# Regrouping the layer-1 weight-folding pairs over batch steps, an engine split constant for the last feed-forward's transposed-activation copies, and an extra wait in its quantizer

A Trainium2 kernel in raw Bass, reviewed for correctness before it was run.

## The reference

~~~python
import numpy as np
import jax
import jax.numpy as jnp
def _softmax(x, axis=-1):
    return jax.nn.softmax(x, axis=axis)
def _gelu(x):
    return jax.nn.gelu(x, approximate=True)
def _silu(x):
    return jax.nn.silu(x)
def _sigmoid(x):
    return jax.nn.sigmoid(x)
def _layernorm(x, axis=-1, eps=1e-05):
    m = jnp.mean(x, axis=axis, keepdims=True)
    v = jnp.var(x, axis=axis, keepdims=True)
    return (x - m) / jnp.sqrt(v + eps)
def _scatter_add(tgt, idx, src, axis=0):
    return tgt.at[idx].add(src)
def _segment_sum(src, seg, n):
    return jax.ops.segment_sum(src, seg, n)
kernel_name = 'mk_xattn_ffn_d2_seqx_r8_519b75'
def setup_inputs(seed: int=0):
    np.random.seed(seed)
    _w = jnp.asarray
    def _rec_inputs():
        import jax
        import jax.numpy as jnp
        _rk = jax.random.key(seed)
        x = 0.5 + 0.2887 * jax.random.normal(jax.random.fold_in(_rk, 1), (4, 256, 256), jnp.float32)
        _lenS = 256 - jax.random.randint(jax.random.fold_in(_rk, 7), (4,), 0, max(1, 256 // 4) + 1, jnp.int32)
        _lenS2 = 256 - jax.random.randint(jax.random.fold_in(_rk, 8), (4,), 0, max(1, 256 // 4) + 1, jnp.int32)
        _ctx_512P = jax.random.normal(jax.random.fold_in(_rk, 11), (4, 16, 64), jnp.float32)
        _ctx_512c = jax.random.dirichlet(jax.random.fold_in(_rk, 511), 0.3 * jnp.ones((16,), jnp.float32), (4, 256))
        _ctx_512t = jnp.einsum('bsk,bkd->bsd', _ctx_512c, _ctx_512P)
        _ctx_512t = _ctx_512t * jax.lax.rsqrt(jnp.mean(jnp.square(_ctx_512t)) + 1e-12) * 0.953939
        ctx_512 = -0.000392918 + 0.999932 * (_ctx_512t + 0.3 * jax.random.normal(jax.random.fold_in(_rk, 611), (4, 256, 64), jnp.float32))
        return (x, ctx_512)
    x, ctx_512 = _rec_inputs()
    def _L0_xattn_setup():
        import jax, jax.numpy as jnp
        import numpy as np
        B, N, D = (16, 256, 64)
        H = 4
        TOP_K_RATIO = 0.3
        key = jax.random.key(seed)
        k1, k2, k3, k4 = jax.random.split(key, 4)
        h = jax.random.normal(k1, (B, N, D), dtype=jnp.float32)
        adj_raw = jax.random.uniform(k2, (B, N, N), dtype=jnp.float32)
        lim = 1.0 / np.sqrt(D)
        Wq = jax.random.uniform(k3, (D, D), minval=-lim, maxval=lim, dtype=jnp.float32)
        Wk = jax.random.uniform(k4, (D, D), minval=-lim, maxval=lim, dtype=jnp.float32)
        gamma_raw = jnp.float32(-0.85)
        return {'h': h, 'adj_raw': adj_raw, 'Wq': Wq, 'Wk': Wk, 'gamma_raw': gamma_raw}
    _L0_xattn_all = _L0_xattn_setup()
    _L0_xattn_in = {k: v for k, v in _L0_xattn_all.items() if k in ('Wq', 'Wk', 'gamma_raw')}
    del _L0_xattn_all
    def _L0_ffn_setup():
        import jax, jax.numpy as jnp
        import numpy as np
        H, I, E = (256, 512, 8)
        B, S = (2, 256)
        key = jax.random.key(seed)
        ks = jax.random.split(key, 5)
        scale = 0.02
        return {'hidden_states': jax.random.normal(ks[0], (B, S, H), dtype=jnp.float32), 'router_w': jax.random.normal(ks[1], (H, E), dtype=jnp.float32) * scale, 'gate_w': jax.random.normal(ks[2], (E, H, I), dtype=jnp.float32) * scale, 'up_w': jax.random.normal(ks[3], (E, H, I), dtype=jnp.float32) * scale, 'down_w': jax.random.normal(ks[4], (E, I, H), dtype=jnp.float32) * scale}
    _L0_ffn_all = _L0_ffn_setup()
    _L0_ffn_in = {k: v for k, v in _L0_ffn_all.items() if k in ('router_w', 'gate_w', 'up_w', 'down_w')}
    del _L0_ffn_all
    def _L1_xattn_setup():
        import jax, jax.numpy as jnp
        import numpy as np
        B, S, L = (2, 128, 128)
        DIM_Q, H, K, D_C, D_CQ, R = (256, 16, 128, 64, 192, 64)
        def _rope_tables(length, dim):
            inv = 1.0 / 10000.0 ** (jnp.arange(0, dim, 2, dtype=jnp.float32) / dim)
            f = jnp.arange(length, dtype=jnp.float32)[:, None] * inv[None, :]
            sin = jnp.repeat(jnp.sin(f), 2, axis=-1)
            cos = jnp.repeat(jnp.cos(f), 2, axis=-1)
            return (sin, cos)
        def _rotate_half(x):
            half = x.shape[-1] // 2
            return jnp.concatenate([-x[..., half:], x[..., :half]], axis=-1)
        def _apply_rope(x, sin, cos):
            return x * cos + _rotate_half(x) * sin
        key = jax.random.key(seed)
        ks = jax.random.split(key, 8)
        return {'hidden_q': jax.random.normal(ks[0], (B, S, DIM_Q), jnp.float32), 'kv_c': jax.random.normal(ks[1], (B, L, D_C), jnp.float32), 'Wq': jax.random.normal(ks[2], (H * K, DIM_Q), jnp.float32) / np.sqrt(DIM_Q).astype(np.float32), 'w_kc_q': jax.random.normal(ks[3], (H, K, D_CQ), jnp.float32) / np.sqrt(K).astype(np.float32), 'w_kc_kv': jax.random.normal(ks[4], (H, K, D_C), jnp.float32) / np.sqrt(K).astype(np.float32), 'W_qr': jax.random.normal(ks[5], (H, D_CQ, R), jnp.float32) / np.float32(np.sqrt(D_CQ) * np.sqrt(R)), 'W_kr': jax.random.normal(ks[6], (H, D_C, R), jnp.float32) / np.sqrt(D_C).astype(np.float32), 'Wo': jax.random.normal(ks[7], (DIM_Q, H * K), jnp.float32) / np.sqrt(H * K).astype(np.float32)}
    _L1_xattn_all = _L1_xattn_setup()
    _L1_xattn_in = {k: v for k, v in _L1_xattn_all.items() if k in ('Wq', 'w_kc_q', 'w_kc_kv', 'W_qr', 'W_kr', 'Wo')}
    del _L1_xattn_all
    def _L1_ffn_setup():
        import jax, jax.numpy as jnp
        import numpy as np
        EPS = 1e-05
        def _quant_weight(w):
            scale = jnp.mean(jnp.abs(w)) + EPS
            wq = jnp.clip(jnp.round(w / scale), -1.0, 1.0)
            return (wq, scale)
        def _quant_act(x):
            s = jnp.max(jnp.abs(x), axis=-1, keepdims=True) / 127.0 + EPS
            xq = jnp.clip(jnp.round(x / s), -128.0, 127.0)
            return (xq, s)
        def _qlinear(x, w):
            wq, ws = _quant_weight(w)
            xq, xs = _quant_act(x)
            y = jnp.einsum('bsi,oi->bso', xq, wq)
            return y * xs * ws
        key = jax.random.key(seed)
        k1, k2, k3, k4 = jax.random.split(key, 4)
        H, I = (256, 1024)
        x = jax.random.normal(k1, (4, 512, H), dtype=jnp.float32)
        w_gate = jax.random.normal(k2, (I, H), dtype=jnp.float32) * (1.0 / np.sqrt(H))
        w_up = jax.random.normal(k3, (I, H), dtype=jnp.float32) * (1.0 / np.sqrt(H))
        w_down = jax.random.normal(k4, (H, I), dtype=jnp.float32) * (1.0 / np.sqrt(I))
        return {'x': x, 'w_gate': w_gate, 'w_up': w_up, 'w_down': w_down}
    _L1_ffn_all = _L1_ffn_setup()
    _L1_ffn_in = {k: v for k, v in _L1_ffn_all.items() if k in ('w_gate', 'w_up', 'w_down')}
    del _L1_ffn_all
    return {'x': x, 'ctx_512': ctx_512, 'L0_xattn_Wq': _L0_xattn_in['Wq'], 'L0_xattn_Wk': _L0_xattn_in['Wk'], 'L0_xattn_gamma_raw': _L0_xattn_in['gamma_raw'], 'L0_ffn_router_w': _L0_ffn_in['router_w'], 'L0_ffn_gate_w': _L0_ffn_in['gate_w'], 'L0_ffn_up_w': _L0_ffn_in['up_w'], 'L0_ffn_down_w': _L0_ffn_in['down_w'], 'L1_xattn_Wq': _L1_xattn_in['Wq'], 'L1_xattn_w_kc_q': _L1_xattn_in['w_kc_q'], 'L1_xattn_w_kc_kv': _L1_xattn_in['w_kc_kv'], 'L1_xattn_W_qr': _L1_xattn_in['W_qr'], 'L1_xattn_W_kr': _L1_xattn_in['W_kr'], 'L1_xattn_Wo': _L1_xattn_in['Wo'], 'L1_ffn_w_gate': _L1_ffn_in['w_gate'], 'L1_ffn_w_up': _L1_ffn_in['w_up'], 'L1_ffn_w_down': _L1_ffn_in['w_down']}
def reference(x, ctx_512, L0_xattn_Wq, L0_xattn_Wk, L0_xattn_gamma_raw, L0_ffn_router_w, L0_ffn_gate_w, L0_ffn_up_w, L0_ffn_down_w, L1_xattn_Wq, L1_xattn_w_kc_q, L1_xattn_w_kc_kv, L1_xattn_W_qr, L1_xattn_W_kr, L1_xattn_Wo, L1_ffn_w_gate, L1_ffn_w_up, L1_ffn_w_down):
    import jax
    import jax.numpy as jnp
    def _L0_xattn_ref(h, adj_raw, Wq, Wk, gamma_raw):
        import jax, jax.numpy as jnp
        import numpy as np
        B, N, D = (16, 256, 64)
        H = 4
        TOP_K_RATIO = 0.3
        b, n, dm = h.shape
        d = dm // H
        Q = (h @ Wq.T).reshape(b, n, H, d).transpose(0, 2, 1, 3)
        K = (h @ Wk.T).reshape(b, n, H, d).transpose(0, 2, 1, 3)
        sim = jnp.einsum('bhnd,bhmd->bnm', Q, K) / (jnp.sqrt(jnp.float32(d)) * H)
        k = max(1, int(n * TOP_K_RATIO))
        topk_vals = jax.lax.top_k(sim, k)[0]
        threshold = topk_vals[:, :, -1:]
        sparse_mask = (sim >= threshold).astype(sim.dtype)
        A_learned = jax.nn.sigmoid(sim) * sparse_mask
        A_learned = (A_learned + jnp.swapaxes(A_learned, -1, -2)) * 0.5
        gamma = jax.nn.sigmoid(gamma_raw)
        return (1.0 - gamma) * adj_raw + gamma * A_learned
    def _L0_ffn_ref(hidden_states, router_w, gate_w, up_w, down_w):
        import jax, jax.numpy as jnp
        import numpy as np
        H, I, E = (256, 512, 8)
        B, S = (2, 256)
        hidden_shape = hidden_states.shape
        x = hidden_states.reshape(-1, hidden_shape[-1])
        route = jax.nn.sigmoid(x @ router_w)
        max_ind = jnp.argmax(route, axis=1)
        max_prob = jnp.take_along_axis(route, max_ind[:, None], axis=1)
        out = jnp.zeros_like(x)
        num_experts = gate_w.shape[0]
        for e in range(num_experts):
            mask = (max_ind == e)[:, None]
            h = jax.nn.silu(x @ gate_w[e]) * (x @ up_w[e])
            out = out + jnp.where(mask, h @ down_w[e], 0.0)
        out = out * max_prob
        return out.reshape(hidden_shape)
    def _L1_xattn_ref(hidden_q, kv_c, Wq, w_kc_q, w_kc_kv, W_qr, W_kr, Wo):
        import jax, jax.numpy as jnp
        import numpy as np
        B, S, L = (2, 128, 128)
        DIM_Q, H, K, D_C, D_CQ, R = (256, 16, 128, 64, 192, 64)
        def _rope_tables(length, dim):
            inv = 1.0 / 10000.0 ** (jnp.arange(0, dim, 2, dtype=jnp.float32) / dim)
            f = jnp.arange(length, dtype=jnp.float32)[:, None] * inv[None, :]
            sin = jnp.repeat(jnp.sin(f), 2, axis=-1)
            cos = jnp.repeat(jnp.cos(f), 2, axis=-1)
            return (sin, cos)
        def _rotate_half(x):
            half = x.shape[-1] // 2
            return jnp.concatenate([-x[..., half:], x[..., :half]], axis=-1)
        def _apply_rope(x, sin, cos):
            return x * cos + _rotate_half(x) * sin
        Bv, Sv, _ = hidden_q.shape
        _, Lv, _ = kv_c.shape
        q_hk = (hidden_q @ Wq.T).reshape(Bv, Sv, H, K)
        q_big = jnp.einsum('bshk,hkq->bshq', q_hk, w_kc_q)
        sin_q, cos_q = _rope_tables(Sv, D_CQ)
        q_big = _apply_rope(q_big, sin_q[None, :, None, :], cos_q[None, :, None, :])
        sin_k, cos_k = _rope_tables(Lv, D_C)
        kv_r = _apply_rope(kv_c, sin_k[None], cos_k[None])
        q_r = jnp.einsum('bshq,hqr->bhsr', q_big, W_qr)
        k_r = jnp.einsum('bld,hdr->bhlr', kv_r, W_kr)
        scores = jnp.einsum('bhsr,bhlr->bhsl', q_r, k_r)
        attn = jax.nn.softmax(scores, axis=-1)
        ctx_c = jnp.einsum('bhsl,bld->bhsd', attn, kv_r)
        ctx_lat = jnp.einsum('bhsd,hkd->bhsk', ctx_c, w_kc_kv)
        ctx = ctx_lat.transpose(0, 2, 1, 3).reshape(Bv, Sv, H * K)
        return ctx @ Wo.T
    def _L1_ffn_ref(x, w_gate, w_up, w_down):
        import jax, jax.numpy as jnp
        import numpy as np
        EPS = 1e-05
        def _quant_weight(w):
            scale = jnp.mean(jnp.abs(w)) + EPS
            wq = jnp.clip(jnp.round(w / scale), -1.0, 1.0)
            return (wq, scale)
        def _quant_act(x):
            s = jnp.max(jnp.abs(x), axis=-1, keepdims=True) / 127.0 + EPS
            xq = jnp.clip(jnp.round(x / s), -128.0, 127.0)
            return (xq, s)
        def _qlinear(x, w):
            wq, ws = _quant_weight(w)
            xq, xs = _quant_act(x)
            y = jnp.einsum('bsi,oi->bso', xq, wq)
            return y * xs * ws
        gate = jax.nn.silu(_qlinear(x, w_gate))
        up = _qlinear(x, w_up)
        return _qlinear(gate * up, w_down)
    x = x + _L0_xattn_ref(ctx_512, _layernorm(x, axis=-1), L0_xattn_Wq, L0_xattn_Wk, L0_xattn_gamma_raw)
    x = x + _L0_ffn_ref(_layernorm(x, axis=-1), L0_ffn_router_w, L0_ffn_gate_w, L0_ffn_up_w, L0_ffn_down_w)
    x = x + _L1_xattn_ref(_layernorm(x, axis=-1), ctx_512, L1_xattn_Wq, L1_xattn_w_kc_q, L1_xattn_w_kc_kv, L1_xattn_W_qr, L1_xattn_W_kr, L1_xattn_Wo)
    x = x + _L1_ffn_ref(_layernorm(x, axis=-1), L1_ffn_w_gate, L1_ffn_w_up, L1_ffn_w_down)
    return x
_drawn_inputs = setup_inputs
def setup_inputs(seed=0):
    import zlib
    import numpy as np
    out = dict(_drawn_inputs(seed))
    spreads = {}
    factors = {'L0_ffn_router_w': 4.373,
     'L0_ffn_gate_w': 4.073,
     'L0_ffn_up_w': 4.043,
     'L0_ffn_down_w': 4.047}
    for name, (base, spread) in spreads.items():
        noise = np.random.default_rng([zlib.crc32(name.encode()), seed]).standard_normal(out[name].shape)
        drawn = base * np.exp(spread * noise) if base else spread * noise
        out[name] = jnp.asarray(drawn.astype(out[name].dtype))
    for name, factor in factors.items():
        out[name] = (out[name] * factor).astype(out[name].dtype)
    return out
~~~

## The kernel before

This version passed the check below.

Parts that the change does not touch are left out, as marked.

~~~python
from contextlib import ExitStack
import concourse.bass as bass
from concourse import mybir
from concourse.alu_op_type import AluOpType as ALU
F32 = mybir.dt.float32
BF16 = mybir.dt.bfloat16
U32 = mybir.dt.uint32
I32 = mybir.dt.int32
ACT = mybir.ActivationFunctionType
AX = mybir.AxisListType.X
P = 128
B, N, D = 4, 256, 256
T = B * N // P
HALVES = N // P
C = D // P
DC = 64
TOPK = max(1, int(N * 0.3))
ROUNDS = -(-TOPK // 8)
E, I = 8, 512
SLOTS = T + E - 1
HEADS, HK, QD, R = 16, 128, 192, 64
PAIRS = HEADS // 2
QH = QD // 2
FI = 1024
MAGIC = 1.5 * 2.0 ** 23
LN_EPS = 1e-5
Q_EPS = 1e-5
LOWEST = -3.0e38
HEADS_OF = (range(0, 6), range(6, 11), range(11, HEADS), ())
PAIRS_OF = ((), (0, 1, 2), (3, 4, 5), (6, 7))
def program(nc, x, ctx, w0q, w0k, gamma, router, gate_w, up_w, down_w, w1q, kcq, kckv, wqr, wkr, wo,
            fg, fu, fd, rope_q, rope_k, out, moe_in, moe_out):
    es = ExitStack()
    with es:
        def sb(name, shape, dt=F32):
            return es.enter_context(nc.sbuf_tensor(name, shape, dt))
        def sem(name):
            return es.enter_context(nc.semaphore(name))
        big = sb("big", [P, 3 * 8192])
        gate_sb = big[:, 0:8192].rearrange("p (e c i) -> p e c i", e=E, c=C)
        up_sb = big[:, 8192:16384].rearrange("p (e c i) -> p e c i", e=E, c=C)
        down_sb = big[:, 16384:24576].rearrange("p (e c i) -> p e c i", e=E, c=I // P)
        w1q_sb = big[:, 0:4096].rearrange("p (h m) -> p h m", h=HEADS)
        kcq_sb = big[:, 4096:7168].rearrange("p (h q) -> p h q", h=HEADS)
        wo_sb = big[:, 8192:12288].rearrange("p (c n) -> p c n", c=C)
        kckv_sb = big[:, 12288:13312].rearrange("p (h d) -> p h d", h=HEADS)
        woT_sb = big[:, 13312:14336].rearrange("p (b h m) -> p b h m", b=2, h=2)
        sim = big[:, 16384:18432].rearrange("p (t m) -> p t m", t=T)
        sig = big[:, 18432:20480].rearrange("p (t m) -> p t m", t=T)
        adj = big[:, 20480:22528].rearrange("p (t m) -> p t m", t=T)
        left = big[:, 22528:23040].rearrange("p (b m) -> p b m", b=2)
        asum = big[:, 23040:23552].rearrange("p (b m) -> p b m", b=2)
        ctx_sb = big[:, 23552:24064].rearrange("p (t d) -> p t d", t=T)
        rT = big[:, 24064:24576].rearrange("p (c n) -> p c n", c=C)
        ctxT_all = big[:, 0:8192].rearrange("p (a n) -> p a n", a=PAIRS)
        cosq = big[:, 8192:8960]
        sinq = big[:, 8960:9728]
        m1 = big[:, 16384:17920].rearrange("p (b j n) -> p b j n", b=2, j=3)
        m2 = big[:, 17920:19456].rearrange("p (b j n) -> p b j n", b=2, j=3)
        roped = big[:, 19456:20992].rearrange("p (b j n) -> p b j n", b=2, j=3)
        probsT = big[:, 20992:22016].rearrange("p (k g n) -> p k g n", k=2, g=4)
        qrT = big[:, 22016:22528].rearrange("p (b n) -> p b n", b=2)
        yg = big[:, 0:2048].rearrange("p (t m) -> p t m", t=T)
        kr_all = sb("kr_all", [P, PAIRS, T * P])
        a_all = sb("a_all", [P, PAIRS, C, 2 * QD])
        m_all = sb("m_all", [P, PAIRS, D])
        x_sb = sb("x_sb", [P, T, D])
        ln_sb = sb("ln_sb", [P, T, D])
        lnT = sb("lnT", [P, C, T * P])
        bufA = sb("bufA", [P, T * P])
        bufB = sb("bufB", [P, T * P])
        ctxT = bufA[0:DC, :]
        kvrT = bufB[0:DC, :]
        uT = lnT[0:DC, 0, :]
        wkr_sb = lnT[0:DC, 1, :]
        kvr = sb("kvr", [P, T, DC])
        krope = sb("krope", [P, 2, HALVES, DC])
        ktmp = ln_sb[:, 0:2, :].rearrange("p a m -> p (a m)").rearrange("p (t d) -> p t d", t=T)
        w0q_sb = sb("w0q_sb", [DC, DC])
        w0k_sb = sb("w0k_sb", [DC, DC])
        g_sb = sb("g_sb", [DC, DC])
        router_sb = sb("router_sb", [P, C, E])
        ident = sb("ident", [P, P])
        identb = sb("identb", [P, P], BF16)
        tri = sb("tri", [P, P], BF16)
        ones = sb("ones", [P, P])
        onesb = sb("onesb", [P, P], BF16)
        zero = sb("zero", [P, D])
        m8 = sb("m8", [P, 2, 8])
        spare = sb("spare", [P, 1])
        stats = sb("stats", [P, T, 6])
        mv = sb("mv", [P, T, 2])
        rstd = sb("rstd", [P, T])
        veps = sb("veps", [P, T])
        neghalf = sb("neghalf", [P, T])
        gam = sb("gam", [P, 4])
        route = sb("route", [P, T, E])
        top = sb("top", [P, T])
        first = sb("first", [P, T])
        eq = sb("eq", [P, T, E])
        onehot = sb("onehot", [P, T, E], BF16)
        eminus = sb("eminus", [P, E])
        kslot = sb("kslot", [P, 8])
        slotno = sb("slotno", [P, SLOTS])
        below = sb("below", [P, E, E])
        cmp = sb("cmp", [P, SLOTS * E])
        nslots = sb("nslots", [P, E])
        offs = sb("offs", [P, E])
        ends = sb("ends", [P, E])
        place = sb("place", [P, T, E])
        posf = sb("posf", [P, T])
        pos = sb("pos", [P, T], U32)
        slot_f = sb("slot_f", [P, SLOTS])
        slot_e = sb("slot_e", [P, SLOTS], I32)
        xs = ln_sb[:, 0:3, :]
# ... lines 116 to 129 left out
        FCHUNKS = B * (PAIRS - 2)
        FW = 3 * FI * D // P // FCHUNKS
# ... lines 132 to 141 left out
        qgub = big[:, 11264:11776].bitcast(BF16)
        qguT = big[:, 22528:23552].bitcast(BF16).rearrange("p (b n) -> p b n", b=2)
        fsum = sb("fsum", [P, 3])
        fscale = sb("fscale", [P, 3])
# ... lines 146 to 151 left out
        psum = es.enter_context(nc.psum_tensor("psum", [P, 8, 512], F32))
        ps = [psum[:, i, :] for i in range(8)]
        psb = [ps[i].bitcast(BF16) for i in range(8)]
        names = """x_in0 x_in1 ctx_in w0_in gam_in router_in rope_k_in wkr_in w1q_in kcq_in wo_in kckv_in
            gate_in up_in down_in zero_out ident_ok masks_ok kvr_ok  ctxT_ps ctxT_ok g_ps g_ok uT_ps uT_ok
# ... lines 157 to 164 left out
            fw_in0 fw_in1 fw_in2 fsum_ok ftot_ps fscale_ok fround_ok fclip_ok fq_ok fT_ps fT_ok fT_ok2 stat3_ok gu_ok rstd3_ok
            s_ok  qb_ok qbT_ps qbT_ok g2_ps u2_ps silu2_ok s2_ok  qb2_ok qb2T_ps qb2T_ok
            yd_ps x4_ok""".split()
        S = {n: sem(n) for n in names}
        def link(eng, name, count, ins):
# ... lines 170 to 172 left out
        CTXT_BANK, UT_BANK = (0, 1, 3, 4), (2, 0, 1, 3)
# ... lines 174 to 350 left out
        def _(act):
# ... lines 352 to 385 left out
            for b in range(B):
                for h in HEADS_OF[b]:
# ... lines 388 to 392 left out
                    else:
                        rest = P - QH
                        act.copy(tiles[:, :, :, QH:P], w[:, :, :, 0:rest])
                        act.copy(a_all[:, h // 2, :, 2 * P:3 * P].rearrange("p c (f q) -> p c f q", f=2), w[:, :, :, rest:QH])\
                           .then_inc(S["a_ok"], 1)
                for a in PAIRS_OF[b]:
                    for i in range(2):
                        act.wait_ge(S["kr_ps"], 2 * a + i + 1)
# ... lines 401 to 420 left out
            def hidden_T(s, n2, ring):
                act.wait_ge(S["hidT_ps"], s + 1)
                if ring:
                    act.wait_ge(S["y_ps"], s - 1)
                act.copy(hidT[:, n2, :], ps[5][:, :]).then_inc(S["hidT_ok"], 1)
            def y_out(s, n2, landed):
                act.wait_ge(S["y_ps"], s + 1)
                if landed is not None:
                    act.wait_ge(S[f"ys_out{n2}"], landed)
                act.copy(ys[:, n2, :], ps[6][:, 0:D]).then_inc(S["ys_ok"], 1)
            act.wait_ge(S["scat_out"], 16 * T)
            def step(s, n2, landed):
                silu(s, n2, past(s, 2))
                if past(s, 1):
                    hidden_T(s - 1, 1 - n2, past(s, 3))
                if not (isinstance(s, int) and s == SLOTS - 1):
                    tokens_T(s + 1, 1 - n2, s if past(s, 1) else None)
                if past(s, 1):
                    y_out(s - 1, 1 - n2, landed)
            tokens_T(0, 0, None)
            for s in range(3):
                step(s, s % 2, None)
            with act.Fori(0, (SLOTS - 5) // 2) as g:
                for j in range(2):
                    step(g * 2 + (3 + j), (1 + j) % 2, g * 16 + 16)
            for s in range(SLOTS - 2, SLOTS):
                step(s, s % 2, 16 * ((s - 1) // 2))
            hidden_T(SLOTS - 1, (SLOTS - 1) % 2, True)
            y_out(SLOTS - 1, (SLOTS - 1) % 2, 16 * ((SLOTS - 1) // 2))
            act.activation(spare[:, :], neghalf[:, 0:1], ACT.Exp)
            for b in range(B):
                act.wait_ge(S["ln2T_ps"], b + 1)
                act.copy(lnT[:, :, b * N:(b + 1) * N], ps[(4, 7)[b % 2]].rearrange("p (c m) -> p c m", c=C)).then_inc(S["ln2T_ok"], 1)
            def small_queries_T(s, n2):
                act.wait_ge(S["qr_ps"], s + 1)
                if past(s, 2):
                    act.wait_ge(S["score_ps"], s - 1)
                act.copy(qrT[:, n2, :], ps[2][:, 0:N]).then_inc(S["qrT_ok"], 1)
            def exponentials(s, n2):
                if past(s, 2):
                    act.wait_ge(S["probT_ps1"], s - 1)
                    act.wait_ge(S["rsum_ok"], s * 2 - 2)
                for g in range(4):
                    if g % 2 == 0:
                        act.wait_ge(S["nmax_ok"], s * 2 + (g // 2 + 1))
                    act.activation(probs[:, n2, g, :], ps[4 + g // 2][:, (g % 2) * N:(g % 2 + 1) * N], ACT.Exp,
                                   bias=nmax[:, n2, g:g + 1], accum_out=psums[:, n2, g:g + 1]).then_inc(S["exp_ok"], 1)
            def pair_context_T(s, p, b):
                act.wait_ge(S["ctxT2_ps"], s + 1)
                act.copy(ctxT_all[:, bass.ds(p, 1), b * N:(b + 1) * N].rearrange("p a n -> p (a n)"),
                         ps[3][:, 0:N]).then_inc(S["ctxT2_ok"], 1)
            small_queries_T(0, 0)
            def body(p, odd):
                for b in range(B):
                    s = p * B + b
                    first, final = (isinstance(p, int) and p == k for k in (0, PAIRS - 1))
                    exponentials(s, b % 2)
                    if past(s, 1):
                        pair_context_T(s - 1, p - (1 if b == 0 else 0), (b - 1) % B)
                    if not (final and b == B - 1):
                        small_queries_T(s + 1, (b + 1) % 2)
                    if not isinstance(p, int):
                        act.wait_ge(S["fscale_ok"], 1)
                        at = bass.ds((s - B) * FW, FW)
                        act.activation(fraw[:, at], fraw[:, at], ACT.Copy, scale=finvs[:, bass.ds(s - B, 1)], bias=MAGIC)\
                           .then_inc(S["fround_ok"], 1)
                    act.wait_ge(S["probT_ps0"], s + 1)
                    if past(s, 1):
                        act.wait_ge(S["ctxT2_ps"], s)
                    act.copy(probsT[:, 0].rearrange("p g n -> p (g n)"), ps[6]).then_inc(S["probT_ok0"], 1)
                    if first and b < 3:
                        act.wait_ge(S[f"fw_in{b}"], 16)
                        if b:
                            act.wait_ge(S["fsum_ok"], b)
                        act.activation(fabs, fraw[:, b * 2048:(b + 1) * 2048], ACT.Abs, accum_out=fsum[:, b:b + 1]).then_inc(S["fsum_ok"], 1)
                    if not isinstance(p, int):
                        act.wait_ge(S["fclip_ok"], s - (B - 1))
                        act.activation(fq[:, at], fraw[:, at], ACT.Copy, bias=-MAGIC).then_inc(S["fq_ok"], 1)
            all_pairs(act, body)
            pair_context_T(PAIRS * B - 1, PAIRS - 1, B - 1)
            for k in range(0, 6, 2):
                act.wait_ge(S["fT_ps"], k + 1)
                act.copy(fT[:, k // 2, (k % 2) * FI:(k % 2 + 1) * FI], psb[2 + k][:, :]).then_inc(S["fT_ok"], 1)
            def quantize(src, f32, b16, scale, ready, t, free, done):
                act.wait_ge(S[ready], t + 1)
                link(act, "act_step", n, act.activation(f32, src, ACT.Copy, scale=scale, bias=MAGIC))
                if t:
                    act.wait_ge(S[free], t)
                act.activation(b16, f32, ACT.Copy, bias=-MAGIC).then_inc(S[done], 1)
            def silu_gate(t):
                act.wait_ge(S["g2_ps"], t + 1)
                if t >= 2:
                    act.wait_ge(S["gu_ok"], t - 1)
                act.activation(silu2[:, t % 2, :], psum[:, 0:2, :].rearrange("p a n -> p (a n)"), ACT.Silu,
                               scale=outs[:, t, 0:1]).then_inc(S["silu2_ok"], 1)
            for t in range(-2, T + 1):
                if t + 2 < T:
                    quantize(ln_sb[:, t + 2, :], qtok, qtokb, qinv[:, 0, t + 2:t + 3], "s_ok", t + 2, "qbT_ps", "qb_ok")
                if t >= 1:
                    act.wait_ge(S["qb2T_ps"], t)
                    if t >= 3:
                        act.wait_ge(S["yd_ps"], t - 2)
                    act.copy(qguT[:, (t - 1) % 2, :], psb[5][:, :]).then_inc(S["qb2T_ok"], 1)
                if t + 2 < T:
                    act.wait_ge(S["qbT_ps"], t + 3)
                    if t >= 0:
                        act.wait_ge(S["u2_ps"], t + 1)
                    act.copy(qtokT[:, t % 2, :], psb[4][:, 0:D]).then_inc(S["qbT_ok"], 1)
                if 0 <= t + 1 < T:
                    silu_gate(t + 1)
                if 0 <= t < T:
                    quantize(gu[:, t % 2, :], qgu, qgub, qinv[:, 1, t:t + 1], "s2_ok", t, "qb2T_ps", "qb2_ok")
        @block.vector
        def _(dve):
            n = [0]
            def moments(t, done):
                link(dve, "dve_step", n, dve.bn_stats(stats[:, t, :], x_sb[:, t, :]))
                dve.bn_aggr(mv[:, t, :], stats[:, t, :]).then_inc(S[done], 1)
            for t in range(T):
                if t % 4 == 0:
                    dve.wait_ge(S[f"x_in{t // 4}"], 16)
                moments(t, "stat_ok")
            def top_k(b):
                dve.wait_ge(S["sim_ok"], 2 * b + 2)
                if b:
                    dve.wait_ge(S["adj_ok"], 2 * b)
                at = [None, None]
                for r in range(ROUNDS):
                    for i in range(2):
                        if at[i]:
                            dve.wait_ge(S["dve_step"], at[i])
                        src = sim[:, 2 * b + i, :] if r == 0 else left[:, i, :]
                        dve.max(out=m8[:, i, :], in_=src).then_inc(S["dve_step"], 1)
                        n[0] += 1
                        at[i] = n[0]
                    if r < ROUNDS - 1:
                        for i in range(2):
                            dve.wait_ge(S["dve_step"], at[i])
                            src = sim[:, 2 * b + i, :] if r == 0 else left[:, i, :]
                            dve.match_replace(out=left[:, i, :], in_to_replace=m8[:, i, :], in_values=src,
                                              imm_value=LOWEST).then_inc(S["dve_step"], 1)
                            n[0] += 1
                            at[i] = n[0]
                    if b and r == 5:
                        new_x(b - 1)
                    if b and r == 8:
                        normalize(b - 1)
                dve.wait_ge(S["sig_ok"], b + 1)
                for i in range(2):
                    dve.wait_ge(S["dve_step"], at[i])
                    t = 2 * b + i
                    kth = (TOPK - 1) % 8
                    dve.scalar_tensor_tensor(out=adj[:, t, :], in0=sim[:, t, :], scalar=m8[:, i, kth:kth + 1],
                                             in1=sig[:, t, :], op0=ALU.is_ge, op1=ALU.mult).then_inc(S["adj_ok"], 1)
            def new_x(b):
                dve.wait_ge(S["adjT_ps"], b + 1)
                dve.wait_ge(S["base_ok"], 2 * b + 2)
                dve.wait_ge(S["gam_ok"], 2)
                dve.wait_ge(S["adj_ok"], 2 * b + 2)
                for i in range(2):
                    t = 2 * b + i
                    link(dve, "dve_step", n, dve.tensor_tensor(asum[:, i, :], ps[adjT_bank(b)][:, i * N:(i + 1) * N], adj[:, t, :], ALU.add))
                for i in range(2):
                    t = 2 * b + i
                    dve.scalar_tensor_tensor(out=x_sb[:, t, :], in0=asum[:, i, :], scalar=gam[:, 3:4],
                                             in1=x_sb[:, t, :], op0=ALU.mult, op1=ALU.add).then_inc(S["x1_ok"], 1)
                for i in range(2):
                    t = 2 * b + i
                    dve.wait_ge(S["x1_ok"], t + 1)
                    moments(t, "stat1_ok")
            def normalize(b):
                dve.wait_ge(S["rstd_ok"], b + 1)
                for t in (2 * b, 2 * b + 1):
                    dve.tensor_scalar(ln_sb[:, t, :], x_sb[:, t, :], mv[:, t, 0:1], rstd[:, t:t + 1],
                                      ALU.subtract, ALU.mult).then_inc(S["ln_ok"], 1)
            for b in range(B):
                top_k(b)
            new_x(B - 1)
            normalize(B - 1)
            dve.wait_ge(S["route_ok"], B)
            dve.wait_ge(S["masks_ok"], 1)
            def te(a):
                return a.unsqueeze(2).to_broadcast([P, T, E])
            def over_t(a):
# ... lines 605 to 687 left out
            normalize_batch(2)
            normalize_batch(3)
            dve.wait_ge(S["rope_q_in"], 32)
            rope_products(0, 0)
            rope_products_rest(0, 0)
            rope_products(1, 1)
            rope_products_rest(1, 1)
            def body(p, odd):
                for b in range(B):
                    s, n2 = p * B + b, b % 2
                    last = isinstance(p, int) and p == PAIRS - 1
                    dve.wait_ge(S["score_ps"], s + 1)
                    if past(s, 2):
                        dve.wait_ge(S["exp_ok"], s * 4 - 4)
                    for g in range(2):
                        dve.tensor_reduce(nmax[:, n2, 2 * g:2 * g + 2], ps[4 + g].rearrange("p (t n) -> p t n", t=2),
                                          AX, ALU.max, negate=True).then_inc(S["nmax_ok"], 1)
                    if not (last and b >= B - 2):
                        rope_products(s + 2, n2)
                    if b == 0 and not last:
                        stage_query_weights(p + 1, 1 - odd)
                    for i in range(2):
                        h = slice(2 * i, 2 * i + 2)
                        dve.wait_ge(S["exp_ok"], s * 4 + (2 * i + 2))
                        dve.reciprocal(rsum[:, n2, h], psums[:, n2, h]).then_inc(S["rsum_ok"], 1)
                        dve.wait_ge(S["rsum_ok"], s * 2 + (i + 1))
                        dve.tensor_tensor(probs[:, n2, h, :], probs[:, n2, h, :],
                                          rsum[:, n2, h].unsqueeze(2).to_broadcast([P, 2, N]), ALU.mult).then_inc(S["probs_ok"], 1)
                    if not (last and b >= B - 2):
                        rope_products_rest(s + 2, n2)
                    if isinstance(p, int) and p == 0 and b == B - 1:
                        dve.wait_ge(S["ftot_ps"], 1)
                        link(dve, "dve_step", n, dve.tensor_scalar(fscale[:, :], ps[3][:, N:N + 3], 1.0 / (FI * D), Q_EPS, ALU.mult, ALU.add))
                        link(dve, "dve_step", n, dve.reciprocal(finv[:, :], fscale[:, :]))
                        dve.tensor_copy(finvs[:, :].rearrange("p (w c) -> p w c", w=3),
                                        finv[:, :].unsqueeze(2).to_broadcast([P, 3, FCHUNKS // 3])).then_inc(S["fscale_ok"], 1)
                    if not isinstance(p, int):
                        dve.wait_ge(S["fround_ok"], s - (B - 1))
                        at = bass.ds((s - B) * FW, FW)
                        dve.tensor_scalar(fraw[:, at], fraw[:, at], MAGIC + 1.0, MAGIC - 1.0, ALU.min, ALU.max).then_inc(S["fclip_ok"], 1)
                    dve.wait_ge(S["probT_ps1"], s + 1)
                    if past(s, 1):
                        dve.wait_ge(S["ctxT2_ps"], s)
                    dve.tensor_copy(probsT[:, 1].rearrange("p g n -> p (g n)"), ps[7]).then_inc(S["probT_ok1"], 1)
            all_pairs(dve, body)
            def add_attention(t):
                dve.wait_ge(S["o_ps"], t + 1)
                dve.tensor_tensor(x_sb[:, t, :], x_sb[:, t, :], ps[o_bank(t)][:, 0:D], ALU.add).then_inc(S["x3_ok"], 1)
                dve.wait_ge(S["x3_ok"], t + 1)
                moments(t, "stat3_ok")
            def row_scale(k, t):
                link(dve, "dve_step", n, dve.tensor_scalar(qs[:, k, t:t + 1], amax[:, k, t:t + 1], 1.0 / 127.0, Q_EPS, ALU.mult, ALU.add))
                dve.reciprocal(qinv[:, k, t:t + 1], qs[:, k, t:t + 1])
                w = slice(0, 2) if k == 0 else slice(2, 3)
                return dve.tensor_scalar(outs[:, t, w], fscale[:, w], qs[:, k, t:t + 1], None, ALU.mult)
            def scale_tokens(t):
                dve.wait_ge(S["rstd3_ok"], t + 1)
                link(dve, "dve_step", n, dve.tensor_scalar(ln_sb[:, t, :], x_sb[:, t, :], mv[:, t, 0:1], rstd[:, t:t + 1],
                                                           ALU.subtract, ALU.mult))
                link(dve, "dve_step", n, dve.tensor_reduce(amax[:, 0, t:t + 1], ln_sb[:, t, :], AX, ALU.max, apply_absolute_value=True))
                row_scale(0, t).then_inc(S["s_ok"], 1)
            def hidden(t):
                dve.wait_ge(S["silu2_ok"], t + 1)
                dve.wait_ge(S["u2_ps"], t + 1)
                dve.scalar_tensor_tensor(
                    out=gu[:, t % 2, :], in0=psum[:, 2:4, :].rearrange("p a n -> p (a n)"), scalar=outs[:, t, 1:2],
                    in1=silu2[:, t % 2, :], op0=ALU.mult, op1=ALU.mult).then_inc(S["gu_ok"], 1)
                dve.wait_ge(S["gu_ok"], t + 1)
                link(dve, "dve_step", n, dve.tensor_reduce(amax[:, 1, t:t + 1], gu[:, t % 2, :], AX, ALU.max, apply_absolute_value=True))
                row_scale(1, t).then_inc(S["s2_ok"], 1)
            def last_x(t):
                dve.wait_ge(S["yd_ps"], t + 1)
                dve.scalar_tensor_tensor(out=x_sb[:, t, :], in0=ps[6][:, 0:D], scalar=outs[:, t, 2:3],
                                         in1=x_sb[:, t, :], op0=ALU.mult, op1=ALU.add).then_inc(S["x4_ok"], 1)
            add_attention(0)
            add_attention(1)
            scale_tokens(0)
            for k in range(1, 6, 2):
                dve.wait_ge(S["fT_ps"], k + 1)
                dve.tensor_copy(fT[:, k // 2, (k % 2) * FI:(k % 2 + 1) * FI], psb[2 + k][:, :]).then_inc(S["fT_ok2"], 1)
            for t in range(-1, T + 2):
                if t + 2 < T:
                    scale_tokens(t + 2)
                if 0 <= t < T:
                    hidden(t)
                if t >= 2:
                    last_x(t - 2)
                if t + 3 < T:
                    add_attention(t + 3)
        @block.tensor
        def _(pe):
            pe.wait_ge(S["w0_in"], 32)
            pe.matmul(ps[2][0:DC, 0:DC], w0q_sb[:, :], w0k_sb[:, :], start=True, stop=True).then_inc(S["g_ps"], 1)
            pe.wait_ge(S["ident_ok"], 2)
            pe.wait_ge(S["ctx_in"], 16)
            for b in range(B):
                for i in range(HALVES):
                    mm = pe.transpose(ps[CTXT_BANK[b]][0:DC, i * P:(i + 1) * P], ctx_sb[:, 2 * b + i, :], ident[:, :])
                mm.then_inc(S["ctxT_ps"], 1)
            pe.wait_ge(S["g_ok"], 1)
            for b in range(B):
                pe.wait_ge(S["ctxT_ok"], b + 1)
                pe.matmul(ps[UT_BANK[b]][0:DC, 0:N], g_sb[:, :], ctxT[:, b * N:(b + 1) * N], start=True, stop=True)\
                  .then_inc(S["uT_ps"], 1)
                pe.wait_ge(S["uT_ok"], b + 1)
                for t in (2 * b, 2 * b + 1):
                    if t >= 3:
                        pe.wait_ge(S["sim_ok"], t - 2)
                    pe.matmul(ps[5 + t % 3][:, 0:N], uT[:, t * P:(t + 1) * P], ctxT[:, b * N:(b + 1) * N],
                              start=True, stop=True).then_inc(S["sim_ps"], 1)
            pe.wait_ge(S["kvr_ok"], B)
            for t in range(T):
                mm = pe.transpose(ps[t // 4][0:DC, (t % 4) * P:(t % 4 + 1) * P], kvr[:, t, :], ident[:, :])
            mm.then_inc(S["kvrT_ps"], 1)
            pe.wait_ge(S["kvrT_ok"], 2)
            pe.wait_ge(S["w1q_in"], 16)
            pe.wait_ge(S["kcq_in"], 16)
            def query_weights(h):
                if h >= 2:
                    pe.wait_ge(S["a_ok"], h - 1)
                for c in range(C):
                    mm = pe.matmul(ps[h % 2][:, c * QD:(c + 1) * QD], w1q_sb[:, h, c * P:(c + 1) * P], kcq_sb[:, h, :],
                                   start=True, stop=True)
                mm.then_inc(S["a_ps"], 1)
            def keys(a):
                for i in range(2):
                    if a:
                        pe.wait_ge(S["kr_ok"], 2 * a - 1 + i)
                    pe.matmul(ps[3 + i][:, :], wkr_sb[:, a * P:(a + 1) * P], kvrT[:, 512 * i:512 * i + 512],
                              start=True, stop=True).then_inc(S["kr_ps"], 1)
            def out_weights_T(a):
                if a >= 2:
                    pe.wait_ge(S["woT_ok"], a - 1)
                for g in range(2):
                    for c in range(C):
                        at = g * D + c * P
                        mm = pe.transpose(ps[5 + a % 2][:, at:at + P], wo_sb[:, c, (2 * a + g) * HK:(2 * a + g + 1) * HK], ident[:, :])
                mm.then_inc(S["woT_ps"], 1)
            def out_weights(a):
                pe.wait_ge(S["woT_ok"], a + 1)
                if a:
                    pe.wait_ge(S["m_ok"], a)
                for g in range(2):
                    mm = pe.matmul(ps[7][g * DC:(g + 1) * DC, 0:D], kckv_sb[:, 2 * a + g, :], woT_sb[:, a % 2, g, :],
                                   start=True, stop=True)
                mm.then_inc(S["m_ps"], 1)
            def router(b):
                if b == 0:
                    pe.wait_ge(S["router_in"], 16)
                pe.wait_ge(S["ln_ok"], 2 * b + 2)
                if b:
                    pe.wait_ge(S["route_ok"], b)
                for c in range(C):
                    for i in range(HALVES):
                        at = c * N + i * P
                        mm = pe.transpose(ps[2][:, at:at + P], ln_sb[:, 2 * b + i, c * P:(c + 1) * P], ident[:, :])
                mm.then_inc(S["lnT_ps"], 1)
                pe.wait_ge(S["lnT_ok"], b + 1)
                for i in range(HALVES):
                    for c in range(C):
                        mm = pe.matmul(ps[2][:, i * E:(i + 1) * E], rT[:, c, i * P:(i + 1) * P], router_sb[:, c, :],
                                       start=(c == 0), stop=(c == C - 1))
                mm.then_inc(S["logit_ps"], 1)
            def adjacency_T(b):
                pe.wait_ge(S["adj_ok"], 2 * b + 2)
                if b == B - 1:
                    pe.wait_ge(S["m_ok"], PAIRS)
                elif b:
                    pe.wait_ge(S["route_ok"], b)
                for i in range(2):
                    for j in range(2):
# ... lines 859 to 863 left out
            for b in range(B):
                for h in HEADS_OF[b]:
                    query_weights(h)
                for a in PAIRS_OF[b]:
                    keys(a)
                    if a == 0:
# ... lines 870 to 897 left out
            def tokens_in(s, j, landed, ring):
# ... lines 899 to 903 left out
                mm.then_inc(S["xsT_ps"], 1)
            def project(s, n2, e, w, bank, done):
                for c in range(C):
                    mm = pe.matmul(ps[bank][:, :], xsT[:, n2, c * P:(c + 1) * P],
                                   w[:, bass.ds(e, 1), c, :].rearrange("p a i -> p (a i)"),
                                   start=(c == 0), stop=(c == C - 1))
                mm.then_inc(S[done], 1)
            def gate(s, n2, e, ring):
                pe.wait_ge(S["xsT_ok"], s + 1)
# ... lines 913 to 1065 left out
            for w in range(3):
                for k in range(2):
                    if (w, k) == (0, 1):
                        pe.wait_ge(S["ctxT2_ok"], PAIRS * B)
                    for j in range(8):
# ... lines 1071 to 1074 left out
                        at += w * FI * D // P
                        mm = pe.transpose(psb[2 + 2 * w + k][:, j * P:(j + 1) * P], fq[:, at:at + P], identb[:, :])
                    mm.then_inc(S["fT_ps"], 1)
            def hidden_T2(t):
                pe.wait_ge(S["qb2_ok"], t + 1)
                if t:
                    pe.wait_ge(S["qb2T_ok"], t)
                for c in range(FI // P):
                    mm = pe.transpose(psb[5][:, c * P:(c + 1) * P], qgub[:, c * P:(c + 1) * P], identb[:, :])
                mm.then_inc(S["qb2T_ps"], 1)
            def tokens_T2(t):
                pe.wait_ge(S["qb_ok"], t + 1)
                if t:
                    pe.wait_ge(S["qbT_ok"], t)
                for c in range(C):
                    mm = pe.transpose(psb[4][:, c * P:(c + 1) * P], qtokb[:, c * P:(c + 1) * P], identb[:, :])
                mm.then_inc(S["qbT_ps"], 1)
            def gate_up(t):
                pe.wait_ge(S["qbT_ok"], t + 1)
                for w, bank, done, free in ((wgT, 0, "g2_ps", "silu2_ok"), (wuT, 2, "u2_ps", "gu_ok")):
                    if t:
                        pe.wait_ge(S[free], t)
                    for i in range(2):
                        for c in range(C):
                            mm = pe.matmul(ps[bank + i][:, :], qtokT[:, t % 2, c * P:(c + 1) * P], w[:, c, i * 512:(i + 1) * 512],
                                           start=(c == 0), stop=(c == C - 1))
                    mm.then_inc(S[done], 1)
            def down2(t):
                pe.wait_ge(S["qb2T_ok"], t + 1)
                if t:
                    pe.wait_ge(S["x4_ok"], t)
                for c in range(FI // P):
                    mm = pe.matmul(ps[6][:, 0:D], qguT[:, t % 2, c * P:(c + 1) * P], wdT[:, c, :],
                                   start=(c == 0), stop=(c == FI // P - 1))
                mm.then_inc(S["yd_ps"], 1)
            for t in range(-1, T + 1):
                if t + 3 < T:
# ... lines 1112 to 1139 left out
_INS = ['x', 'ctx_512', 'L0_xattn_Wq', 'L0_xattn_Wk', 'L0_xattn_gamma_raw', 'L0_ffn_router_w', 'L0_ffn_gate_w',
        'L0_ffn_up_w', 'L0_ffn_down_w', 'L1_xattn_Wq', 'L1_xattn_w_kc_q', 'L1_xattn_w_kc_kv', 'L1_xattn_W_qr',
        'L1_xattn_W_kr', 'L1_xattn_Wo', 'L1_ffn_w_gate', 'L1_ffn_w_up', 'L1_ffn_w_down']
def kernel(**inputs):
# ... lines 1144 to 1149 left out
    for name in _INS:
# ... lines 1151 to 1154 left out
        args.append(nc.dram_tensor(f"in_{name}_dram", a.shape, _mybir.dt.from_np(a.dtype), kind="ExternalInput").ap())
    for name, a in (("rope_q", _rope_queries()), ("rope_k", _np.stack(_rope(N, DC)))):
        arrays[f"in_{name}_dram"] = a
        args.append(nc.dram_tensor(f"in_{name}_dram", a.shape, _mybir.dt.float32, kind="ExternalInput").ap())
    args.append(nc.dram_tensor("out_0_dram", (B, N, D), _mybir.dt.float32, kind="ExternalOutput").ap())
    for name in ("moe_in", "moe_out"):
        args.append(nc.dram_tensor(name, (SLOTS * P, D), _mybir.dt.float32, kind="Internal").ap())
# ... lines 1162 to 1165 left out
~~~

## The change

The change rebalances the key and output weight folding that runs under the top-k phase: pair 6 moves from the last batch step to the one before, which leaves one pair ahead of the final adjacency transpose. It also adds a constant, `ON_DVE`, that says how many of the last `qguT` evacuations the vector engine takes over from the scalar engine; it is set to 0. The quantizer now waits on its own completion semaphore before it overwrites its fp32 scratch, so that this order no longer rests on the scalar engine's copy between trips.

~~~diff
--- before.py
+++ after.py
@@ -25,10 +25,11 @@
 MAGIC = 1.5 * 2.0 ** 23
 LN_EPS = 1e-5
 Q_EPS = 1e-5
 LOWEST = -3.0e38
+ON_DVE = 0
 HEADS_OF = (range(0, 6), range(6, 11), range(11, HEADS), ())
-PAIRS_OF = ((), (0, 1, 2), (3, 4, 5), (6, 7))
+PAIRS_OF = ((), (0, 1, 2), (3, 4, 5, 6), (7,))
 def program(nc, x, ctx, w0q, w0k, gamma, router, gate_w, up_w, down_w, w1q, kcq, kckv, wqr, wkr, wo,
             fg, fu, fd, rope_q, rope_k, out, moe_in, moe_out):
     es = ExitStack()
     with es:
@@ -502,8 +503,10 @@
                 act.wait_ge(S["fT_ps"], k + 1)
                 act.copy(fT[:, k // 2, (k % 2) * FI:(k % 2 + 1) * FI], psb[2 + k][:, :]).then_inc(S["fT_ok"], 1)
             def quantize(src, f32, b16, scale, ready, t, free, done):
                 act.wait_ge(S[ready], t + 1)
+                if t:
+                    act.wait_ge(S[done], t)
                 link(act, "act_step", n, act.activation(f32, src, ACT.Copy, scale=scale, bias=MAGIC))
                 if t:
                     act.wait_ge(S[free], t)
                 act.activation(b16, f32, ACT.Copy, bias=-MAGIC).then_inc(S[done], 1)
@@ -515,9 +518,9 @@
                                scale=outs[:, t, 0:1]).then_inc(S["silu2_ok"], 1)
             for t in range(-2, T + 1):
                 if t + 2 < T:
                     quantize(ln_sb[:, t + 2, :], qtok, qtokb, qinv[:, 0, t + 2:t + 3], "s_ok", t + 2, "qbT_ps", "qb_ok")
-                if t >= 1:
+                if 1 <= t <= T - ON_DVE:
                     act.wait_ge(S["qb2T_ps"], t)
                     if t >= 3:
                         act.wait_ge(S["yd_ps"], t - 2)
                     act.copy(qguT[:, (t - 1) % 2, :], psb[5][:, :]).then_inc(S["qb2T_ok"], 1)
@@ -769,8 +772,12 @@
                 if t + 2 < T:
                     scale_tokens(t + 2)
                 if 0 <= t < T:
                     hidden(t)
+                if T - ON_DVE < t <= T:
+                    dve.wait_ge(S["qb2T_ps"], t)
+                    dve.wait_ge(S["yd_ps"], t - 2)
+                    dve.tensor_copy(qguT[:, (t - 1) % 2, :], psb[5][:, :]).then_inc(S["qb2T_ok"], 1)
                 if t >= 2:
                     last_x(t - 2)
                 if t + 3 < T:
                     add_attention(t + 3)
~~~

## The check

The check is the build for the chip, then a run in the instruction-level simulator with its race detector on. The run must end, and the outputs must be finite and agree with the reference within bounds. The ways it can end:

A. it passes
B. a data race: two accesses to the same memory (SBUF, PSUM or DRAM) that nothing orders, a PSUM bank conflict among them
C. a semaphore race: a wait that different increments can meet, or an increment or clear that is not ordered with a wait and can change what the wait sees
D. deadlock or hang: instructions wait on each other for ever, whether the build finds the cycle, the simulator stops, or the run times out
E. NaN or inf turns up in an output or on the way
F. wrong values: finite, but they differ from the reference by more than the check allows
G. a read of memory that was never written or still holds another tile's data, or an access out of bounds
H. the build refuses the kernel: no space, an operand or instruction that the hardware rules do not allow, or a check of the builder such as low-precision accumulation
I. the chip stops the program with an error

## The review, before the run

**Engine split, `ON_DVE = 0`.** The scalar loop is `range(-2, T + 1)` with T = 8, so `1 <= t <= T - ON_DVE` selects t = 1..8, exactly what `t >= 1` selected. On the vector engine `T - ON_DVE < t <= T` reads 8 < t <= 8 and is never true, so no `tensor_copy` is emitted. `qb2T_ok` still gets eight increments, all from the scalar engine. `down2(t)` waits for t+1 and `hidden_T2(t)` for t, at most 8. Bank 5 and `qguT` keep one evacuating engine, so no second reader or mixed incrementer appears.

**New wait in `quantize`.** `act.wait_ge(S[done], t)` waits for the increment of call t-1, issued earlier by the same engine. Calls run t = 0..7 for both `qb_ok` and `qb2_ok`, so the waits are 1..7 against eight increments, and no wait asks for an increment that comes later in the stream.
- For `qb_ok`, the previous trip already passed `act.wait_ge(S["qbT_ps"], t + 3)`. That transpose follows `pe.wait_ge(S["qb_ok"], t + 1)`, so the new wait is implied.
- For `qb2_ok`, the same trip already passed `act.wait_ge(S["qb2T_ps"], t)`, and `hidden_T2` waits on `qb2_ok` first. This one is implied too.

The wait only makes explicit the write-after-read order on `qtok` and `qgu`. It cannot block for ever, and each semaphore shown has one incrementing engine.

**Pair regrouping.** `PAIRS_OF` still lists 0..7 once each, in ascending order. The tensor and scalar loops shown both iterate over it, so producer and evacuator move together. All waits shown are indexed by a, not by b:
- `keys(6)` needs `kr_ok` 11 and 12. Pairs 0..5 supply 12, in order, so bank 3 and then bank 4 are free. `keys(7)` needs 13 and 14 from pair 6.
- `out_weights_T(6)` needs `woT_ok` 5 and writes bank 5; pair 7 needs 6 and writes bank 6.
- `out_weights(6)` needs `woT_ok` 7 and `m_ok` 6; pair 7 needs 8 and 7. Bank 7 is therefore evacuated before reuse.
- On the scalar side, `kr_ps` waits for `2 * a + i + 1`, matching the two increments per pair.

**Interaction with adjacency and router.** `adjacency_T` at b = 3 waits for `m_ok` = `PAIRS` = 8. Pair 7 still sits in step 3, so the total is reached where it was before. At b = 1 and 2 it waits for `route_ok`, which suggests bank 2, shared with the router and not with banks 3 to 7 used by the pairs. Pair 6 in step 2 thus does not appear to meet a pending adjacency result. `new_x(2)` is ordered by `adjT_ps`, and router(2) by `ln_ok` 6.

The pair work waits only on tensor-scalar handshakes in the code shown, not on top-k. One more pair in step 2 delays router(1) and the scalar work behind it, but adds no cycle.

**Aliases in `big`.** `wo_sb`, `kckv_sb` and `woT_sb` lie in columns 8192..14336, later reused by `up_sb`. The regrouping leaves pair 7 last, so a reload gated on total counts is unaffected. `wkr_sb` lies in `lnT`; the overwrite visible is the `ln2T` copy after the experts. `kr_all` and `m_all` have a separate slice per pair.

**Numerics, shapes, initialisation.** No operand, dtype or accumulation flag changes. Every pair slice is still written once.

**Least trusted place.** The elided bodies of the two pair loops, and `adjT_bank`, could depend on a fixed pair-to-step layout. A hard-coded pair number there could pair evacuations wrongly and deadlock, or let bank 5, 6 or 7 collide. The Trainium skill's PSUM page says two engines on one bank and quadrant at once raise an error, so such a slip would be reported. Nothing visible suggests one: the waits are by pair index, and step 1 (three pairs) and old step 3 (two pairs) already ran with different group sizes.

Chances: A 93%, B 2%, C 1%, D 2%, E 0.3%, F 0.7%, G 0.5%, H 0.3%, I 0.2%.

Forecast: A

## The result

The version passed the check.

## An earlier try

An earlier version of this change failed with a data race:

~~~text
RaceCondition: Single-core race (core 0)
WRITE(big) without proper synchronization with prior op READ(big) which is Activation instruction #484, but this WRITE is only synchronized with Activation instructions through #483.
Prior Instruction I-1765 : ACT Activation wait:S[qb2T_ps]>=6 out=[dt.bfloat16@big_set+22528:[[49152, 128], [1, 1024]]] in=[dt.float32@big_set+10240:[[24576, 128], [1, 1024]], -12582912, 1, 0] func=ActivationFunctionType.Copy  update:S[qb2_ok]++1
Current Instruction I-1767 : ACT Activation wait:S[s2_ok]>=8 out=[dt.float32@big_set+10240:[[24576, 128], [1, 1024]]] in=[dt.float32@big_set+13824:[[24576, 128], [1, 1024]], 12582912, dt.float32@qinv_set+15:[[16, 128], [1, 1]], 0] func=ActivationFunctionType.Copy  update:S[act_step]++1
~~~

From that version to this one:

~~~diff
--- before.py
+++ after.py
@@ -20,19 +20,19 @@
 SLOTS = T + E - 1
 HEADS, HK, QD, R = 16, 128, 192, 64
 PAIRS = HEADS // 2
 QH = QD // 2
 FI = 1024
 MAGIC = 1.5 * 2.0 ** 23
 LN_EPS = 1e-5
 Q_EPS = 1e-5
 LOWEST = -3.0e38
-ON_DVE = 4
+ON_DVE = 0
 HEADS_OF = (range(0, 6), range(6, 11), range(11, HEADS), ())
 PAIRS_OF = ((), (0, 1, 2), (3, 4, 5, 6), (7,))
 def program(nc, x, ctx, w0q, w0k, gamma, router, gate_w, up_w, down_w, w1q, kcq, kckv, wqr, wkr, wo,
             fg, fu, fd, rope_q, rope_k, out, moe_in, moe_out):
     es = ExitStack()
     with es:
         def sb(name, shape, dt=F32):
             return es.enter_context(nc.sbuf_tensor(name, shape, dt))
         def sem(name):
@@ -498,18 +498,20 @@
                         act.wait_ge(S["fclip_ok"], s - (B - 1))
                         act.activation(fq[:, at], fraw[:, at], ACT.Copy, bias=-MAGIC).then_inc(S["fq_ok"], 1)
             all_pairs(act, body)
             pair_context_T(PAIRS * B - 1, PAIRS - 1, B - 1)
             for k in range(0, 6, 2):
                 act.wait_ge(S["fT_ps"], k + 1)
                 act.copy(fT[:, k // 2, (k % 2) * FI:(k % 2 + 1) * FI], psb[2 + k][:, :]).then_inc(S["fT_ok"], 1)
             def quantize(src, f32, b16, scale, ready, t, free, done):
                 act.wait_ge(S[ready], t + 1)
+                if t:
+                    act.wait_ge(S[done], t)
                 link(act, "act_step", n, act.activation(f32, src, ACT.Copy, scale=scale, bias=MAGIC))
                 if t:
                     act.wait_ge(S[free], t)
                 act.activation(b16, f32, ACT.Copy, bias=-MAGIC).then_inc(S[done], 1)
             def silu_gate(t):
                 act.wait_ge(S["g2_ps"], t + 1)
                 if t >= 2:
                     act.wait_ge(S["gu_ok"], t - 1)
                 act.activation(silu2[:, t % 2, :], psum[:, 0:2, :].rearrange("p a n -> p (a n)"), ACT.Silu,
~~~

## Which parts matter

Each of these was run through the same check:

- the change without its part at lines 506 to 506 (from `link(act, "act_step", n, act.activation(f32, src, ACT.Copy, scale=scal`) of the kernel before: passed the check
- the change without its part at lines 773 to 773 (from `if t >= 2:`) of the kernel before: passed the check

## Why

**Engine split.** With `ON_DVE = 0` and T = 8, `1 <= t <= T - ON_DVE` selects trips 1 to 8, the same trips as the old `t >= 1`. The vector condition `T - ON_DVE < t <= T` reads 8 < t <= 8 and emits nothing. The run without the vector block also passed, as it must if the block is empty. So the scalar engine still makes all eight `qguT` copies out of bank 5 and all eight `qb2T_ok` increments.

**The scratch `qgu`.** Each call of `quantize` writes the fp32 scratch in its first activation and reads it in its second. The next call's first activation must not overwrite the scratch before that read ends. In the hidden-state chain, trip t has already passed `act.wait_ge(S["qb2T_ps"], t)` in the copy block. The transpose behind that count is `hidden_T2(t - 1)`, which waits for `qb2_ok` to reach t, and that increment is attached to the reading activation. The order is therefore closed through the tensor engine.

The new line `act.wait_ge(S[done], t)` states the same order directly. The run without it passed, so at `ON_DVE = 0` the check does not need it. It cannot hang either, because it waits on an increment issued earlier by the same engine.

**The slip that broke it.** The earlier try had `ON_DVE = 4` and no such wait. Trips 5 to 8 of the copy then moved to the vector engine, and the scalar engine lost the copy block's `qb2T_ps` waits there along with the copies. The `qb2T_ps` wait inside `quantize` stands after its first activation, too late to order that overwrite. The race report's two instructions can be counted out. The prior one waits for `qb2T_ps` at 6, so it is the second activation of `quantize` for token tile 6. The current one waits for `s2_ok` at 8, so it is the first activation for tile 7.

In trip 7 the scalar engine runs neither the token quantizer (`t + 2 < T` fails) nor `silu_gate` (`0 <= t + 1 < T` fails), so only `s2_ok` is left. On the vector engine, `hidden(7)` stands before that trip's `qb2T_ps` wait. The `qb2T_ps` waits ahead of `s2_ok` 8 therefore reach at most 6, which covers tile 5's read and not tile 6's.

Trips 5 and 6 were not reported. There the scalar engine still had `silu_gate` waits on tensor-engine work, which may have supplied the order. The tensor loop that would show it is partly left out.

**The token chain.** Calls on `qtok` are closed by the previous trip's `act.wait_ge(S["qbT_ps"], t + 3)`, which in the call's own numbering is a count of t. `tokens_T2` reaches that count only after `qb_ok` reaches t.

**Pair regrouping.** `PAIRS_OF` still lists 0 to 7 once each, in ascending order, and both loops shown take it from the same tuple. The handshakes go by pair number: `keys(6)` waits for `kr_ok` 11 and 12, and `out_weights(6)` for `woT_ok` 7 and `m_ok` 6. Pair 7 stays in step 3, before the visible `m_ok` wait for `PAIRS` in `adjacency_T`. The earlier try carried the same tuple, and its reported race lay in the last feed-forward, far past this section.

**Not settled.** `ON_DVE = 4` with the new wait was not run. The wait would order the reported pair, but a split of `qb2T_ok` increments over two engines was never shown clean. Because `ON_DVE = 0` makes the split inert, the run without the wait emits the same instructions as the new tuple alone. The change without the tuple was not run.

## On a chip

The simulator pass leaves open whether scalar-engine activations overlap on silicon closely enough for an unordered overwrite of `qgu` to corrupt data. The Trainium skill's page "VectorE: DVE Perf Modes" measures stale same-engine read-after-write on the vector engine, and for a ScalarE accumulator output used as the next operation's scale, but nothing shown measures a write after a read on the scalar engine. No chip run is shown.

## The review in hindsight

The forecast was right. The step that decided it was "This one is implied too": it traced `act.wait_ge(S["qb2T_ps"], t)` through `hidden_T2` to `qb2_ok` and concluded that the added wait only restates an existing order. The run without the wait passed, which confirms it. The review also evaluated both conditions with T = 8 and found the vector block empty, and the run without that block agrees. Counting the pair handshakes by index closed the regrouping on the visible lines, and the elided loop bodies were named as the least trusted place. Nothing printed shows a flaw in it that bears on the outcome.

## What to carry to other kernels

A wait placed for one instruction often also orders a later one on the same engine. When a copy moves to another engine, list what else its waits were protecting, above all scratch that the old engine writes and reads itself. Check the last trips of the loop separately, because guarded blocks drop out there and take their waits with them. A direct wait on the reader's own completion semaphore keeps such an order independent of where the copy runs.
